# A change to a kernel

A Trainium2 kernel in raw Bass. Each change is traced through the code before it is run; then its result is given, and at the end why.

## The inputs

From the reference program:

~~~python
kernel_name = 'mk_cond_resid_d2_seqx_r2_b19722'
_drawn_inputs = setup_inputs
def setup_inputs(seed: int=0):
    np.random.seed(seed)
    _w = jnp.asarray
    def _rec_inputs():
        import jax
        import jax.numpy as jnp
        _rk = jax.random.key(seed)
        x = -0.000125 + 0.9999 * jax.random.normal(jax.random.fold_in(_rk, 1), (8, 512, 2048), jnp.float32)
        _lenS = 512 - jax.random.randint(jax.random.fold_in(_rk, 7), (8,), 0, max(1, 512 // 4) + 1, jnp.int32)
        _lenS2 = 512 - jax.random.randint(jax.random.fold_in(_rk, 8), (8,), 0, max(1, 512 // 4) + 1, jnp.int32)
        itok_B_3_7 = jax.random.randint(jax.random.fold_in(_rk, 11), (8,), 3, 8, jnp.int32)
        itok_B_0_23 = jax.random.randint(jax.random.fold_in(_rk, 12), (8,), 0, 24, jnp.int32)
        return (x, itok_B_3_7, itok_B_0_23)
    x, itok_B_3_7, itok_B_0_23 = _rec_inputs()
    def _L0_cond_setup():
        import jax, jax.numpy as jnp
        import numpy as np
        MAX_LORAS, OUT, IN = (8, 2048, 2048)
        B, S = (4, 1024)
        key = jax.random.key(seed)
        k1, k2, k3 = jax.random.split(key, 3)
        x = jax.random.normal(k1, (B, S, IN), dtype=jnp.float32)
        weight = jax.random.normal(k2, (MAX_LORAS, OUT, IN), dtype=jnp.float32) * 0.02
        adapter_ids = jax.random.randint(k3, (B,), 0, MAX_LORAS, dtype=jnp.int32)
        return {'x': x, 'weight': weight, 'adapter_ids': adapter_ids}
    _L0_cond_all = _L0_cond_setup()
    _L0_cond_in = {k: v for k, v in _L0_cond_all.items() if k in ('weight',)}
    del _L0_cond_all
    def _L1_cond_setup():
        import jax, jax.numpy as jnp
        import numpy as np
        R = 16
        ALPHA = 32
        SCALING = ALPHA / R
        SLOTS = 32
        IN_F = 2048
        OUT_F = 2048
        B, T = (8, 512)
        key = jax.random.key(seed)
        k1, k2, k3, k4, k5, k6 = jax.random.split(key, 6)
        x = jax.random.normal(k1, (B, T, IN_F), dtype=jnp.float32)
        adapter_mapping = jax.random.randint(k2, (B,), 0, SLOTS, dtype=jnp.int32)
        W = jax.random.normal(k3, (OUT_F, IN_F), dtype=jnp.float32) * 0.02
        b = jax.random.normal(k4, (OUT_F,), dtype=jnp.float32) * 0.02
        lora_As = jax.random.normal(k5, (SLOTS, IN_F, R), dtype=jnp.float32) * 0.02
        lora_Bs = jax.random.normal(k6, (SLOTS, R, OUT_F), dtype=jnp.float32) * 0.02
        return {'x': x, 'adapter_mapping': adapter_mapping, 'W': W, 'b': b, 'lora_As': lora_As, 'lora_Bs': lora_Bs}
    _L1_cond_all = _L1_cond_setup()
    _L1_cond_in = {k: v for k, v in _L1_cond_all.items() if k in ('W', 'b', 'lora_As', 'lora_Bs')}
    del _L1_cond_all
    return {'x': x, 'itok_B_3_7': itok_B_3_7, 'itok_B_0_23': itok_B_0_23, 'L0_cond_weight': _L0_cond_in['weight'], 'L1_cond_W': _L1_cond_in['W'], 'L1_cond_b': _L1_cond_in['b'], 'L1_cond_lora_As': _L1_cond_in['lora_As'], 'L1_cond_lora_Bs': _L1_cond_in['lora_Bs']}
def setup_inputs(seed=0):
    import zlib
    import numpy as np
    out = dict(_drawn_inputs(seed))
    spreads = {}
    factors = {'L1_cond_b': 5.385}
    for name, (base, spread) in spreads.items():
        noise = np.random.default_rng([zlib.crc32(name.encode()), seed]).standard_normal(out[name].shape)
        drawn = base * np.exp(spread * noise) if base else spread * noise
        out[name] = jnp.asarray(drawn.astype(out[name].dtype))
    for name, factor in factors.items():
        out[name] = (out[name] * factor).astype(out[name].dtype)
    return out
~~~

## The kernel

This version passes the check below. Parts that the changes do not touch are left out, as marked.

~~~python
from contextlib import ExitStack
import concourse.bass as bass
from concourse import mybir
P = 128
F32 = mybir.dt.float32
F32R = mybir.dt.float32r
I32 = mybir.dt.int32
ALU = mybir.AluOpType
ACT = mybir.ActivationFunctionType
LORA_SCALING = 32.0 / 16.0
A_SUM = [(2, 0, ALU.subtract), (0, 3, ALU.add), (2, 3, ALU.add), (0, None, None), (0, 1, ALU.add), (3, None, None),
         (1, 3, ALU.subtract)]
S6, S7, S1, S3, S4 = range(5)
B_SUM = [S6, S1, None, S3, None, S4, S7]
B_PLAIN = [None, None, 0, None, 3, None, None]
INTO = [((3, 1),), ((0, 1), (3, 1)), ((2, 1), (3, -1)), ((1, 1), (3, 1)), ((0, -1), (1, 1)), ((0, -1), (2, -1)),
        ((0, 1),)]
FIRST = [1, 3, 2, 0]
LAST = [6, 4, 5, 3]
BEGINS = [(S1, S4, S6), (S3,), (S7,), ()]
ADDS = [(), (S6,), (), (S1, S7)]
SUBTRACTS = [(), (), (S4,), (S3,)]
INNER = 7
IN_X = [True, False, True, False, True, True, False]
BEGIN = [True, True, False, False, False, False, True]
INNER_INTO = [0, 3, 1, 1, 3, 2, 0]
INNER_FIRST = [0, 2, 5, 1]
INNER_LAST = [6, 3, 5, 4]
PLACE = [0, 0, 0, 3, 1, 0, 2]
BANK_BEFORE = [2, 2, 2, 2, 2, 1, 3]
HAS_SUM = [False, True, True, False, True, True, False]
LOW_RANK = {(0, 4): 0, (0, 5): 4, (1, 4): 8, (1, 5): 12, (2, 0): 16, (2, 4): 20, (2, 5): 24, (3, 0): 28,
            (3, 4): 32, (3, 5): 36, (4, 0): 40, (4, 4): 44, (4, 5): 48, (5, 0): 52, (5, 5): 56, (6, 0): 60}
LOW_RANK_OF = [(3, 0), (1, 0), (1, 1), (3, 1), (0, 0), (2, 0), (2, 1), (0, 1)]
def build(nc, xT, ids0, ids1, w0T, w1T, bias, lora_a, lora_b, yT):
    NB, XC, _, KX, TOK = xT.shape
    ADAPTERS, NT, _, KT, _ = w0T.shape
    SLOTS, _, _, R = lora_a.shape
    HALF = KT // 2
    PARTS = 2
    NG = P // (2 * R)
    TILES = NB * NT
    Q = NT // 4
    OUTER = len(A_SUM)
    PER_GROUP = OUTER * INNER
    SEQ = (NB // 4) * PER_GROUP
    UNITS = OUTER * Q
    WL = 5
    BM = 7
    SPLITS = 2
    LOW = 4 * Q * 4
    XS = XC + 1
    WARM = 14
    def scratch(name, shape):
        return nc.dram_tensor(name, shape, F32, kind="Internal").ap()
    x1s = scratch("x1s", (NB, NT, P, TOK))
    xss = scratch("xss", (NB // 4, 5, 2, HALF, P, TOK))
    w1s = scratch("w1s", (PER_GROUP, Q, P, Q, P))
    hs = scratch("hs", (NB, P, TOK))
    bs = scratch("bs", (NB, 2, P, HALF * P))
    def x1_writes(n):
        quad = n % NT // HALF * 2 + n // NT % 4 // 2
        return 1 + len(BEGINS[quad] + ADDS[quad] + SUBTRACTS[quad])
    def x1_stores(n):
        return sum(x1_writes(i) for i in range(n % 2, n + 1, 2))
    def x_rows(b, c):
        place = (b * XC + c + XC - 1) % XS
        return slice(place * KX, (place + 1) * KX)
    def xc_sums(until):
        return sum(HAS_SUM[s % INNER] for s in range(until))
    def low_rank_tile(s):
        outer, j = divmod(s, INNER)
        first = LOW_RANK.get((outer % OUTER, j))
        return None if first is None else outer // OUTER * LOW + first
    def low_rank_place(i):
        group, e = divmod(i, LOW)
        quad, right = LOW_RANK_OF[e // HALF]
        row, m = divmod(e % HALF, Q)
        return group * 4 + quad % 2 * 2 + right, quad // 2 * HALF + e % HALF, quad, row * 2 + right, m
    with ExitStack() as ctx:
        def sem(name):
            return ctx.enter_context(nc.semaphore(name))
        bias_sb = ctx.enter_context(nc.sbuf_tensor("bias_sb", [P, NT], F32))
        ids_sb = ctx.enter_context(nc.sbuf_tensor("ids_sb", [1, 2, NB], I32))
        banks = [ctx.enter_context(nc.psum_tensor(f"bank{i}", [P, TOK], F32)) for i in range(8)]
        with ExitStack() as first:
            def sb1(name, shape, dt=F32):
                return first.enter_context(nc.sbuf_tensor(name, shape, dt))
            q_raw = [sb1(f"q_raw{i}", [P, 2, HALF, P]) for i in range(3)]
            sb1("q_rest", [P, 1920 - KX * TOK])
            x_raw = sb1("x_raw", [P, XS * KX, TOK])
# ... lines 92 to 108 left out
        with ExitStack() as second:
            def sb2(name, shape, dt=F32):
                return second.enter_context(nc.sbuf_tensor(name, shape, dt))
# ... lines 112 to 127 left out
        bank_y, bank_x = banks[0:4], banks[4:8]
# ... lines 129 to 149 left out
        a_hi_done = sem("a_hi_done")
        a_ready = sem("a_ready")
        b_loaded = sem("b_loaded")
        b_hi_done = sem("b_hi_done")
        b_ready = sem("b_ready")
# ... lines 155 to 159 left out
        b_stored = sem("b_stored")
# ... lines 161 to 168 left out
        bm_loaded = [sem(f"bm_loaded{i}") for i in range(BM)]
        low_rank_done = sem("low_rank_done")
# ... lines 171 to 179 left out
        acc_free = sem("acc_free")
        W_FIRST = [(0, 0), (1, 0), (0, 1), (1, 1), (0, 2), (0, 3), (1, 2), (1, 3)]
        def w_parts(n):
            return 2 * PARTS if n < 2 else PARTS
        def w_ks(n, part):
            size = KT // w_parts(n)
            return slice(part * size, (part + 1) * size)
        def w_count(n, part):
            if n < 2:
                return W_FIRST.index((n, part)) + 1
            return len(W_FIRST) + (n - 2) * PARTS + part + 1
        def w_done(n):
            return w_count(n, w_parts(n) - 1)
        def unit_quads(u):
            return [quad for quad in A_SUM[u // Q][:2] if quad is not None]
        def q_sum_count(u, step):
            return sum(len(unit_quads(i)) - 1 + 4 for i in range(u)) + (step > 0) * (len(unit_quads(u)) - 1) + (
                0, 0, 2, 3, 4)[step]
        def q_load_count(u, buf):
            return sum((v + i) % 3 == buf for v in range(u + 1) for i in range(len(unit_quads(v))))
        def piece(u, which):
            return q_raw[u % 3][:, which // 2, which % 2 * Q:(which % 2 + 1) * Q]
        def place_of(group, quad, i):
            return group * 4 + quad % 2 * 2 + i % 2, quad // 2 * HALF + i // 2 * Q
        C_LOADS = {4: (3, 3), 7: (3, 1), 11: (3, 2), 14: (0, 0), 16: (0, 3), 19: (0, 1), 22: (0, 2),
                   25: (1, 0), 28: (1, 2), 31: (1, 1), 34: (1, 3), 37: (2, 0), 40: (2, 2), 43: (2, 1), 46: (2, 3)}
        q_store = [[(0, 0), (6, 1), (5, 3)], [(1, 3), (4, 2)], [(2, 0)], [(3, 1)]]
        Q_STORES = [3, 5, 6, 7]
        block = ctx.enter_context(nc.Block())
        @block.sync
        def _(sp):
            def load_x_first(c):
                sp.dma_start(x_raw[:, x_rows(0, c)], xT[0, c]).then_inc(x_first[c], 16)
            sp.dma_start(ids_sb[:, 0, :], ids0).then_inc(ids0_loaded, 16)
            for c in range(2):
                load_x_first(c)
            sp.wait_ge(ids0_loaded, 16)
            for b in range(NB):
                adapter = sp.value_load(ids_sb[0:1, 0, b:b + 1], min_val=0, max_val=ADAPTERS - 1)
                for t in range(NT):
                    n = b * NT + t
                    s = n % 2
                    for i, (first_n, part) in enumerate(W_FIRST if n == 0 else ()):
                        ks = w_ks(first_n, part)
                        sp.dma_start(w_raw[first_n][:, ks], w0T[bass.ds(adapter, 1), first_n, :, ks]
                                     .rearrange("a p k o -> (a p) k o")).then_inc(w_first[first_n][part], 16)
                        for c in ((), (2,), (3,), (), (4, 5), (6, 7), (), ())[i]:
                            load_x_first(c)
                    if n >= 2:
                        sp.wait_ge(w_ready, w_done(n - 2))
                        for part in range(PARTS):
                            ks = w_ks(n, part)
                            sp.dma_start(w_raw[s][:, ks], w0T[bass.ds(adapter, 1), t, :, ks]
                                         .rearrange("a p k o -> (a p) k o")).then_inc(w_loaded[s][part], 16)
                    if n == 1:
                        sp.dma_start(ids_sb[:, 1, :], ids1).then_inc(ids1_loaded, 16)
                        sp.dma_start(bias_sb[:], bias).then_inc(bias_loaded, 16)
            def load_bm(i):
                b, o = low_rank_place(i)[0:2]
                sp.dma_start(bm[i % BM][:].bitcast(F32), bs[b, o // HALF, :, o % HALF * P:(o % HALF + 1) * P]
                             ).then_inc(bm_loaded[i % BM], 16)
            def load_hm(i):
                place = i // NT % 2
                sp.dma_start(hm[place][:].bitcast(F32), hs[low_rank_place(i)[0]]).then_inc(hm_loaded[place], 16)
            sp.wait_ge(q_stored, UNITS * INNER * 16)
            sp.wait_ge(x1_sum, TILES - NT + KX)
            for s in range(SEQ):
                for m in range(Q):
                    n = s * Q + m
                    if n >= WL:
                        sp.wait_ge(acc_done, n - WL + 1)
                    sp.dma_start(wl[n % WL][:, 1].bitcast(F32), w1s[s % PER_GROUP, m]).then_inc(wl_loaded[n % WL], 16)
                    if n == 2 * WL:
                        sp.wait_ge(b_stored, NB * 2 * 16)
                        for i in range(BM):
                            load_bm(i)
                        load_hm(0)
                        load_hm(NT)
                    old = low_rank_tile((n - WL) // Q) if n >= WL else None
                    if old is not None:
                        i = old + (n - WL) % Q
                        sp.wait_ge(low_rank_done, i + 1)
                        if i + BM < 2 * LOW:
                            load_bm(i + BM)
                        if (i + 1) % NT == 0 and i + 1 + NT < 2 * LOW:
                            sp.wait_ge(h_stored, NB * 16)
                            load_hm(i + 1 + NT)
            b, t = place_of(SEQ // PER_GROUP - 1, 0, INNER_INTO[INNER - 1])
            for m in range(1, Q, 2):
                sp.wait_ge(acc_free, (SEQ - 1) * Q + m + 1)
                sp.dma_start(yT[b, t + m], c0[:, INNER_INTO[INNER - 1], m]).then_inc(y0_last, 16)
            sp.wait_ge(y0_last, Q // 2 * 16)
        @block.gpsimd
        def _(pool):
            def load_x(b, c):
                pool.dma_start(x_raw[:, x_rows(b, c)], xT[b, c]).then_inc(x_loaded[c], 16)
            def load_a(b):
                slot = pool.value_load(ids_sb[0:1, 1, b:b + 1], min_val=0, max_val=SLOTS - 1)
                pool.dma_start(a_raw[:], lora_a[bass.ds(slot, 1)]
                               .rearrange("s p k r -> (s p) k r")).then_inc(a_loaded, 16)
            def load_b(b, half):
                if 2 * b + half > 0:
                    pool.wait_ge(b_ready, 2 * b + half)
                slot = pool.value_load(ids_sb[0:1, 1, b:b + 1], min_val=0, max_val=SLOTS - 1)
                for copy in range(P // R):
                    pool.dma_start(b_raw[copy * R:(copy + 1) * R, :],
                                   lora_b[bass.ds(slot, 1), :, half * HALF * P:(half + 1) * HALF * P]
                                   .rearrange("s r n -> (s r) n")).then_inc(b_loaded, 16)
            def store_b(b, half):
                pool.wait_ge(b_ready, 2 * b + half + 1)
                pool.dma_start(bs[b, half], b_mix[:].bitcast(F32)).then_inc(b_stored, 16)
            def store_h(b):
                pool.wait_ge(h_ready, (b + 1) * (NG // 2))
                pool.dma_start(hs[b], h_mix[:].bitcast(F32)).then_inc(h_stored, 16)
            def load_q(u):
                for i, quad in enumerate(unit_quads(u)):
                    buf = (u + i) % 3
                    for row in range(2):
                        tile = quad // 2 * HALF + row * Q + u % Q
                        ks = slice(quad % 2 * HALF, quad % 2 * HALF + HALF)
                        pool.dma_start(q_raw[buf][:, row], w1T[tile, :, ks]).then_inc(q_loaded[buf], 16)
            def store_q(u, step):
                if step == 0:
                    pool.wait_ge(q_loaded[u % 3], q_load_count(u, u % 3) * 2 * 16)
                pool.wait_ge(q_added, q_sum_count(u, step + 1))
                for j, which in q_store[step]:
                    pool.dma_start(w1s[u // Q * INNER + j, u % Q], piece(u, which)).then_inc(q_stored, 16)
            def load_xq(outer, q):
                group, o = divmod(outer, OUTER)
                row, right = q // 2 * Q, q % 2
                if B_SUM[o] is None:
                    source = x1s[group * 4 + B_PLAIN[o] % 2 * 2 + right,
                                 B_PLAIN[o] // 2 * HALF + row:B_PLAIN[o] // 2 * HALF + row + Q]
                else:
                    source = xss[group, B_SUM[o], right, row:row + Q]
                pool.dma_start(xq[q][:], source.rearrange("t p n -> p t n")).then_inc(xq_loaded[q], 16)
            def load_c(group, quad, i):
                b, t = place_of(group, quad, i)
                pool.dma_start(c_sum[quad][:, i], x1s[b, t:t + Q].rearrange("t p n -> p t n")
                               ).then_inc(c_loaded[quad][i], 16)
            def wl_lo(n):
                pool.wait_ge(wl_hi_done, n + 1)
                w = wl[n % WL]
                pool.tensor_tensor(w[:, 1], w[:, 1].bitcast(F32), w[:, 0].bitcast(F32), ALU.subtract
                                   ).then_inc(wl_ready, 1)
# ... lines 325 to 330 left out
            for b in range(NB):
                for t in range(NT):
                    n = b * NT + t
                    s = n % 2
                    quad = t // HALF * 2 + b % 4 // 2
                    pool.wait_ge(x1_sum, n + 1)
                    if n == TILES - 1:
                        load_c(0, 3, 0)
                    pool.dma_start(x1s[b, t], x1_raw[s][:]).then_inc(x1_stored[s], 16)
                    for i in BEGINS[quad]:
                        pool.dma_start(xss[b // 4, i, b % 2, t % HALF], x1_raw[s][:]).then_inc(x1_stored[s], 16)
                    for i in ADDS[quad]:
                        pool.dma_start(xss[b // 4, i, b % 2, t % HALF], x1_raw[s][:],
                                       accum_op=ALU.add).then_inc(x1_stored[s], 16)
                    for i in SUBTRACTS[quad]:
                        negatives += 1
                        pool.wait_ge(x1_neg_done, negatives)
                        pool.dma_start(xss[b // 4, i, b % 2, t % HALF], x1_neg[s][:],
                                       accum_op=ALU.add).then_inc(x1_stored[s], 16)
                    if t % KX == KX - 1:
                        next_b, next_c = divmod(b * XC + t // KX + XS, XC)
                        if next_b < NB:
                            load_x(next_b, next_c)
                    if t in (0, 6):
                        load_b(b, t // 6)
                    if t in (4, 10):
                        store_b(b, t // 10)
                    if t == 3 and b < NB - 1:
                        pool.wait_ge(a_ready, (b + 1) * NG)
                        load_a(b + 1)
                    if t == 1 and b > 0:
                        store_h(b - 1)
                    if n < UNITS * 4:
                        u, step = divmod(n, 4)
                        store_q(u, step)
                        if step == 1 and u + 1 < UNITS:
                            pool.wait_ge(q_stored, u * INNER * 16)
                            load_q(u + 1)
# ... lines 369 to 380 left out
            for n in range(3, SEQ * Q + 13):
# ... lines 382 to 384 left out
                outer, j = divmod(s, INNER)
                if step == 3 and s >= 0:
                    if outer < SEQ // INNER - 1 and j in (3, 4, 5):
                        pool.wait_ge(xc_ready, (s + 2) * SPLITS)
                        for q in ((1, 3), (0,), (2,))[j - 3]:
                            load_xq(outer + 1, q)
                if n == 10:
                    store_h(NB - 1)
                if n == 17:
                    pool.wait_ge(h_stored, NB * 16)
                    pool.wait_ge(b_stored, NB * 2 * 16)
                    for i in range(2):
                        pool.wait_ge(x1_stored[i], x1_stores(TILES - 2 + i) * 16)
                if n in C_LOADS:
                    load_c(0, *C_LOADS[n])
                if step == 1 and s >= 1:
                    for done, load in ((s - 1, False), (s - 3, True)):
                        if not 0 <= done < SEQ:
                            continue
                        done_outer, done_j = divmod(done, INNER)
                        group, o = divmod(done_outer, OUTER)
                        i = INNER_INTO[done_j]
                        for quad, _ in INTO[o]:
                            if LAST[quad] == o and INNER_LAST[i] == done_j:
                                b, t = place_of(group, quad, i)
                                if load and group == 0:
                                    pool.wait_ge(y_stored[quad][i], 16)
                                    load_c(1, quad, i)
                                if not load and done < SEQ - 1:
                                    pool.wait_ge(acc_free, (done + 1) * Q)
                                    pool.dma_start(yT[b, t:t + Q].rearrange("t p n -> p t n"), c_sum[quad][:, i]
                                                   ).then_inc(y_stored[quad][i], 16)
            for quad in range(4):
                for i in range(4):
                    last = LAST[quad] == OUTER - 1 and INNER_LAST[i] == INNER - 1
                    pool.wait_ge(y_stored[quad][i], (1 if last else 2) * 16)
        @block.scalar
        def _(act):
            def w_hi_part(n, part):
                s = n % 2
                if n < 2:
                    act.wait_ge(w_first[n][part], 16)
                else:
                    act.wait_ge(w_loaded[s][part], n // 2 * 16)
                ks = w_ks(n, part)
                act.activation(w_hi[s][:, ks], w_raw[s][:, ks], ACT.Copy).then_inc(w_hi_done, 1)
            def x_hi_part(b, c):
                if b == 0:
                    act.wait_ge(x_first[c], 16)
                else:
                    act.wait_ge(x_loaded[c], b * 16)
                act.activation(x_hi[:, c * KX:(c + 1) * KX, :], x_raw[:, x_rows(b, c), :],
                               ACT.Copy).then_inc(x_hi_done, 1)
            def a_hi(b):
                act.wait_ge(a_loaded, (b + 1) * 16)
                for g in range(NG):
                    act.activation(a_mix[:, :, g, 0:R], a_raw[:], ACT.Copy).then_inc(a_hi_done, 1)
            def h_hi(b):
                act.wait_ge(h_done, b + 1)
                if b > 0:
                    act.wait_ge(h_stored, b * 16)
                act.activation(h_mix[:], h_sum[:], ACT.Copy).then_inc(h_hi_done, 1)
            def b_hi(b, half):
                act.wait_ge(b_loaded, (2 * b + half + 1) * 16 * (P // R))
                if b + half > 0:
                    act.wait_ge(b_stored, (2 * b + half) * 16)
                act.activation(b_mix[:], b_raw[:], ACT.Copy, scale=LORA_SCALING).then_inc(b_hi_done, 1)
            def x1_hi_part(n):
                s = n % 2
                act.wait_ge(x1_sum, n + 1)
                if n >= 2:
                    old_b, old_t = divmod(n - 2, NT)
                    if old_t < NT - 1:
                        act.wait_ge(h_part, old_b * (NT - 1) + old_t + 1)
                    else:
                        act.wait_ge(h_done, old_b + 1)
                act.activation(x1_hi[s][:], x1_raw[s][:], ACT.Copy).then_inc(x1_hi_done, 1)
                if n % NT >= HALF:
                    act.wait_ge(x1_stored[s], x1_stores(n - 2) * 16)
                    act.activation(x1_neg[s][:], x1_raw[s][:], ACT.Copy, scale=-1.0).then_inc(x1_neg_done, 1)
            def wl_hi(n):
                act.wait_ge(wl_loaded[n % WL], (n // WL + 1) * 16)
                if n >= WL:
                    act.wait_ge(acc_done, n - WL + 1)
                act.activation(wl[n % WL][:, 0], wl[n % WL][:, 1].bitcast(F32), ACT.Copy).then_inc(wl_hi_done, 1)
            def xc_hi(s, h):
                ks = slice(h * (Q // SPLITS), (h + 1) * (Q // SPLITS))
                place = PLACE[s % INNER]
                if s >= 2:
                    act.wait_ge(acc_done, (s - 1) * Q)
                if HAS_SUM[s % INNER]:
                    act.wait_ge(term_done, xc_sums(s) * SPLITS + h + 1)
                else:
                    act.wait_ge(xq_loaded[place], (s // INNER + 1) * 16)
                act.activation(xc[s % 2][:, 0, ks], xq[place][:, ks], ACT.Copy).then_inc(xc_hi_done, 1)
            for c in range(XC):
                x_hi_part(0, c)
# ... lines 482 to 488 left out
            for b in range(NB):
                for t in range(NT):
# ... lines 491 to 508 left out
                    if n == TILES - 4:
                        act.wait_ge(x1_sum, TILES - HALF + KX)
                        for h in range(SPLITS):
                            xc_hi(0, h)
# ... lines 513 to 517 left out
            for n in range(3, SEQ * Q):
                s, m = divmod(n, Q)
                wl_hi(n)
                if m >= 2 and s + 1 < SEQ:
                    xc_hi(s + 1, m - 2)
                if n == 4:
                    h_hi(NB - 1)
            b, t = place_of(SEQ // PER_GROUP - 1, 0, INNER_INTO[INNER - 1])
            for m in range(0, Q, 2):
# ... lines 527 to 530 left out
        def _(dve):
            def w_lo_part(n, part):
                s = n % 2
                ks = w_ks(n, part)
                dve.wait_ge(w_hi_done, w_count(n, part))
                dve.tensor_tensor(w_lo[s][:, ks], w_raw[s][:, ks], w_hi[s][:, ks].bitcast(F32),
                                  ALU.subtract).then_inc(w_ready, 1)
            def x_lo_part(b, c):
                ks = slice(c * KX, (c + 1) * KX)
                dve.wait_ge(x_hi_done, b * XC + c + 1)
                dve.tensor_tensor(x_lo[:, ks, :], x_raw[:, x_rows(b, c), :], x_hi[:, ks, :].bitcast(F32),
                                  ALU.subtract).then_inc(x_ready, 1)
            def a_lo(b):
                for g in range(NG):
                    dve.wait_ge(a_hi_done, b * NG + g + 1)
                    dve.tensor_tensor(a_mix[:, :, g, R:2 * R], a_raw[:], a_mix[:, :, g, 0:R].bitcast(F32),
                                      ALU.subtract).then_inc(a_ready, 1)
            def h_lo(b):
                dve.wait_ge(h_hi_done, b + 1)
                for g in range(1, NG, 2):
                    rows = slice(g * 2 * R, (g + 1) * 2 * R)
                    dve.tensor_tensor(h_mix[rows, :], h_sum[rows, :], h_mix[rows, :].bitcast(F32),
                                      ALU.subtract).then_inc(h_ready, 1)
            def b_lo(b, half):
                dve.wait_ge(b_hi_done, 2 * b + half + 1)
                dve.scalar_tensor_tensor(out=b_mix[P // 2:P, :], in0=b_raw[P // 2:P, :], scalar=LORA_SCALING,
                                         in1=b_mix[P // 2:P, :].bitcast(F32), op0=ALU.mult,
                                         op1=ALU.subtract).then_inc(b_ready, 1)
            def add_low_rank(i, bank):
                b, o, quad, inner, m = low_rank_place(i)
                dve.wait_ge(low_rank_done, i + 1)
                dve.wait_ge(c_loaded[quad][inner], (i // LOW + 1) * 16)
                tile = c_sum[quad][:, inner, m]
                dve.scalar_tensor_tensor(out=tile, in0=bank[:], scalar=bias_sb[:, o:o + 1], in1=tile, op0=ALU.add,
                                         op1=ALU.add).then_inc(low_rank_added, 1)
            def sum_q(u, step):
                a = [piece(u, which) for which in range(4)]
# ... lines 568 to 574 left out
                if step == 1:
# ... lines 576 to 578 left out
                    dve.wait_ge(q_added, q_sum_count(u, 1) + 1)
                    dve.tensor_tensor(a[2], a[0], a[2], ALU.subtract).then_inc(q_added, 1)
                if step == 2:
                    dve.wait_ge(q_added, q_sum_count(u, 2))
                    dve.tensor_tensor(a[0], a[3], a[0], ALU.subtract).then_inc(q_added, 1)
                if step == 3:
                    dve.wait_ge(q_added, q_sum_count(u, 3))
                    dve.tensor_tensor(a[1], a[1], a[0], ALU.subtract).then_inc(q_added, 1)
            def add_terms(s, h):
                if s >= SEQ or not HAS_SUM[s % INNER]:
                    return
                j, loads = s % INNER, (s // INNER + 1) * 16
                ks = slice(h * (Q // SPLITS), (h + 1) * (Q // SPLITS))
                into = xq[PLACE[j]][:, ks]
                if j == 1:
                    dve.wait_ge(xq_loaded[1], loads)
                    dve.wait_ge(xc_ready, (s - 1) * SPLITS + h + 1)
                    dve.tensor_tensor(into, xq[1][:, ks], into, ALU.subtract).then_inc(term_done, 1)
                if j in (2, 4):
                    dve.wait_ge(xq_loaded[3], loads)
                    dve.wait_ge(xc_ready, (s - 1) * SPLITS + h + 1)
                    dve.tensor_tensor(into, xq[3][:, ks], into, ALU.subtract).then_inc(term_done, 1)
                if j == 5:
                    dve.wait_ge(xq_loaded[2], loads)
                    dve.tensor_tensor(into, xq[2][:, ks], into, ALU.subtract).then_inc(term_done, 1)
            def xc_lo(s, h):
                if s >= SEQ:
                    return
                ks = slice(h * (Q // SPLITS), (h + 1) * (Q // SPLITS))
                dve.wait_ge(xc_hi_done, s * SPLITS + h + 1)
                dve.tensor_tensor(xc[s % 2][:, 1, ks], xq[PLACE[s % INNER]][:, ks], xc[s % 2][:, 0, ks].bitcast(F32),
                                  ALU.subtract).then_inc(xc_ready, 1)
            dve.memset(x_lo[:, KT - 2:].bitcast(F32), 0.0).then_inc(zeros_ready, 1)
            for c in range(XC):
# ... lines 613 to 622 left out
            for b in range(NB):
                for t in range(NT):
# ... lines 625 to 638 left out
                    dve.tensor_tensor(x1_lo[s][:], x1_raw[s][:], x1_hi[s][:].bitcast(F32),
                                      ALU.subtract).then_inc(x1_ready, 1)
                    if t == NT - 1 and b < NB - 1:
                        x_lo_part(b + 1, XC - 1)
# ... lines 643 to 655 left out
            for h in range(SPLITS):
                xc_lo(1, h)
            h_lo(NB - 1)
            for h in range(SPLITS):
                add_terms(2, h)
            dve.wait_ge(bias_loaded, 16)
            for s in range(SEQ):
                outer, j = divmod(s, INNER)
                group, o = divmod(outer, OUTER)
                i = INNER_INTO[j]
                bank = bank_x if IN_X[j] else bank_y
                first_low = low_rank_tile(s)
                for m in range(Q):
                    dve.wait_ge(acc_done, s * Q + m + 1)
                    if s > 0:
                        dve.wait_ge(acc_free, (s - 1) * Q + m + 1)
                    for quad, sign in INTO[o]:
                        tile = c_sum[quad][:, i, m]
                        if m == 0 and FIRST[quad] == o and INNER_FIRST[i] == j:
                            dve.wait_ge(c_loaded[quad][i], (group + 1) * 16)
                        if sign > 0:
                            op = dve.tensor_tensor(tile, bank[m][:], tile, ALU.add)
                        else:
                            op = dve.tensor_tensor(tile, tile, bank[m][:], ALU.subtract)
                    op.then_inc(acc_free, 1)
                    if first_low is not None:
                        dve.wait_ge(acc_free, s * Q + m + 1)
                        add_low_rank(first_low + m, bank_y[m])
                    if s > 0 and m in (0, 1):
                        xc_lo(s + 1, m)
                    if m == Q - 1 and s > 0:
                        for h in range(SPLITS):
                            add_terms(s + 2, h)
        @block.tensor
        def _(pe):
            def add_h(n):
                b, t, s = n // NT, n % NT, n % 2
                pe.wait_ge(x1_ready, n + 1)
                if t == 0:
                    pe.wait_ge(a_ready, (b + 1) * NG)
                    if b > 0:
                        pe.wait_ge(h_ready, b * (NG // 2))
                a_k = a_mix[:, t, :, :].rearrange("p q r -> p (q r)")
                pe.matmul(h_sum[:], a_k, x1_hi[s][:], start=(t == 0), stop=False)
                mm = pe.matmul(h_sum[:], a_k, x1_lo[s][:], start=False, stop=(t == NT - 1))
                mm.then_inc(h_done if t == NT - 1 else h_part, 1)
            def add_first(n, k):
                b, t, s = n // NT, n % NT, n % 2
                size = KT // w_parts(n)
                if k % size == 0:
                    pe.wait_ge(w_ready, w_count(n, k // size))
                if t == 0 and k % KX == 0:
                    pe.wait_ge(x_ready, b * XC + k // KX + 1)
                pe.matmul(sums[s][:], w_hi[s][:, k, :], x_hi[:, k, :], start=(k == 0), stop=False)
                pe.matmul(sums[s][:], w_hi[s][:, k, :], x_lo[:, k, :], start=False, stop=False)
                mm = pe.matmul(sums[s][:], w_lo[s][:, k, :], x_hi[:, k, :], start=False, stop=(k == KT - 1))
                if k == KT - 1:
                    mm.then_inc(tile_done, 1)
                elif t == NT - 1 and k % KX == KX - 1:
                    mm.then_inc(x_free, 1)
            pe.wait_ge(zeros_ready, 1)
            for i in range(WARM):
                mm = pe.matmul(banks[7][:], x_lo[:, KT - 2, 0:P], x_lo[:, KT - 1, :], start=(i == 0),
                               stop=(i == WARM - 1))
            mm.then_inc(zeros_used, 1)
            for b in range(NB):
                for t in range(NT):
                    n = b * NT + t
                    s = n % 2
                    if n >= 2:
                        pe.wait_ge(x1_sum, n - 1)
                        for k in range(KT):
                            add_first(n, k)
                    if n == 1:
# ... lines 730 to 733 left out
                        for i in range(2):
                            for k in range(HALF, KT):
                                add_first(i, k)
                    if n > 0:
                        add_h(n - 1)
            for s in range(SEQ):
                outer, j = divmod(s, INNER)
                bank = bank_x if IN_X[j] else bank_y
                first_low, before = low_rank_tile(s), low_rank_tile(s - 1)
                for m in range(Q):
                    n = s * Q + m
                    w, x = wl[n % WL], xc[s % 2]
                    if s >= BANK_BEFORE[j]:
                        pe.wait_ge(acc_free, (s - BANK_BEFORE[j]) * Q + m + 1)
                    if s == 1 and m == 2:
                        pe.wait_ge(h_ready, NB * (NG // 2))
                    if j in (1, 6) and before is not None:
                        pe.wait_ge(low_rank_added, before + m + 1)
                    pe.wait_ge(wl_hi_done, n + 1)
                    for p, (w_part, x_part) in enumerate(((0, 0), (1, 0), (0, 1)) if m == 0 else
                                                         ((0, 0), (0, 1), (1, 0))):
                        if w_part == 1:
                            pe.wait_ge(wl_ready, n + 1)
                        for k in range(Q):
                            if m == 0 and k % (Q // SPLITS) == 0 and p != 1:
                                pe.wait_ge((xc_hi_done, xc_ready)[x_part], s * SPLITS + k // (Q // SPLITS) + 1)
                            mm = pe.matmul(bank[m][:], w[:, w_part, k, :], x[:, x_part, k, :],
                                           start=(p == 0 and k == 0 and BEGIN[j]), stop=(p == 2 and k == Q - 1),
                                           skip_group_check=not BEGIN[j])
                    mm.then_inc(acc_done, 1)
                    if n == 0:
                        add_h(TILES - 1)
                    if first_low is not None:
                        i = first_low + m
                        if j == 5 and before is not None:
                            pe.wait_ge(low_rank_added, before + m + 1)
                        elif s > 0:
                            pe.wait_ge(acc_free, (s - 1) * Q + m + 1)
                        pe.wait_ge(hm_loaded[i // NT % 2], (i // NT // 2 + 1) * 16)
                        pe.wait_ge(bm_loaded[i % BM], (i // BM + 1) * 16)
                        pe.matmul(bank_y[m][:], bm[i % BM][:], hm[i // NT % 2][:], start=True, stop=True
                                  ).then_inc(low_rank_done, 1)
def kernel(x, itok_B_3_7, itok_B_0_23, L0_cond_weight, L1_cond_W, L1_cond_b, L1_cond_lora_As, L1_cond_lora_Bs):
    import numpy as np
    import concourse.bacc as bacc
    from concourse.bass_utils import run_bass_kernel_spmd
    nb, tok, d = x.shape
    nt, kt, kx = d // P, d // P, 2
    c = np.ascontiguousarray
    arrays = {
        "xT": c(x.reshape(nb, tok, kt // kx, kx, P).transpose(0, 2, 4, 3, 1)),
        "ids0": c(itok_B_3_7.reshape(1, nb)),
        "ids1": c(itok_B_0_23.reshape(1, nb)),
        "w0T": c(L0_cond_weight.reshape(-1, nt, P, kt, P).transpose(0, 1, 4, 3, 2)),
        "w1T": c(L1_cond_W.reshape(nt, P, kt, P).transpose(0, 3, 2, 1)),
        "bias": c(L1_cond_b.reshape(nt, P).T),
        "lora_a": c(L1_cond_lora_As.reshape(-1, kt, P, L1_cond_lora_As.shape[2]).transpose(0, 2, 1, 3)),
        "lora_b": c(L1_cond_lora_Bs),
    }
    nc = bacc.Bacc("TRN2", target_bir_lowering=False, num_devices=1, dynamic_dma_scratch_size=4096)
    args = [nc.dram_tensor(name, a.shape, mybir.dt.from_np(a.dtype), kind="ExternalInput").ap()
            for name, a in arrays.items()]
    yT = nc.dram_tensor("yT", (nb, nt, P, tok), F32, kind="ExternalOutput").ap()
    build(nc, *args, yT)
    r = run_bass_kernel_spmd(nc, [arrays], core_ids=[0])
    return c(r.results[0]["yT"].reshape(nb, d, tok).transpose(0, 2, 1))
~~~

## The check

Each version is built for the chip and then run in the instruction-level simulator with its race detector on. The run must end, and the outputs must be finite and agree with the reference within bounds. A version can fail by a data race, a semaphore race, a deadlock, NaN or inf, wrong values, a read of memory that it has not written, or a refusal by the build. The simulator fills memory that was never written with NaN and refuses most reads of bytes that still belong to an earlier tile.

## Change 1, to the kernel above

~~~diff
--- before.py
+++ after.py
@@ -39,6 +39,8 @@
     HALF = KT // 2
     PARTS = 2
     NG = P // (2 * R)
+    A_HI = NG + NG // 2
+    ROWS = P // 2
     TILES = NB * NT
     Q = NT // 4
     OUTER = len(A_SUM)
@@ -57,7 +59,7 @@
     xss = scratch("xss", (NB // 4, 5, 2, HALF, P, TOK))
     w1s = scratch("w1s", (PER_GROUP, Q, P, Q, P))
     hs = scratch("hs", (NB, P, TOK))
-    bs = scratch("bs", (NB, 2, P, HALF * P))
+    bs = scratch("bs", (NB, 2, HALF // 2, P, P))
     def x1_writes(n):
         quad = n % NT // HALF * 2 + n // NT % 4 // 2
         return 1 + len(BEGINS[quad] + ADDS[quad] + SUBTRACTS[quad])
@@ -234,10 +236,10 @@
                     if n == 1:
                         sp.dma_start(ids_sb[:, 1, :], ids1).then_inc(ids1_loaded, 16)
                         sp.dma_start(bias_sb[:], bias).then_inc(bias_loaded, 16)
-            def load_bm(i):
-                b, o = low_rank_place(i)[0:2]
-                sp.dma_start(bm[i % BM][:].bitcast(F32), bs[b, o // HALF, :, o % HALF * P:(o % HALF + 1) * P]
-                             ).then_inc(bm_loaded[i % BM], 16)
+            def load_bm(pair):
+                b, o = low_rank_place(2 * pair)[0:2]
+                sp.dma_start(bm[pair % BM][:].bitcast(F32), bs[b, o // HALF, o % HALF // 2]
+                             ).then_inc(bm_loaded[pair % BM], 16)
             def load_hm(i):
                 place = i // NT % 2
                 sp.dma_start(hm[place][:].bitcast(F32), hs[low_rank_place(i)[0]]).then_inc(hm_loaded[place], 16)
@@ -250,17 +252,17 @@
                         sp.wait_ge(acc_done, n - WL + 1)
                     sp.dma_start(wl[n % WL][:, 1].bitcast(F32), w1s[s % PER_GROUP, m]).then_inc(wl_loaded[n % WL], 16)
                     if n == 2 * WL:
-                        sp.wait_ge(b_stored, NB * 2 * 16)
+                        sp.wait_ge(b_stored, NB * 4 * 16)
                         for i in range(BM):
                             load_bm(i)
                         load_hm(0)
                         load_hm(NT)
                     old = low_rank_tile((n - WL) // Q) if n >= WL else None
-                    if old is not None:
+                    if old is not None and (n - WL) % 2 == 1:
                         i = old + (n - WL) % Q
                         sp.wait_ge(low_rank_done, i + 1)
-                        if i + BM < 2 * LOW:
-                            load_bm(i + BM)
+                        if i // 2 + BM < LOW:
+                            load_bm(i // 2 + BM)
                         if (i + 1) % NT == 0 and i + 1 + NT < 2 * LOW:
                             sp.wait_ge(h_stored, NB * 16)
                             load_hm(i + 1 + NT)
@@ -279,15 +281,19 @@
                                .rearrange("s p k r -> (s p) k r")).then_inc(a_loaded, 16)
             def load_b(b, half):
                 if 2 * b + half > 0:
-                    pool.wait_ge(b_ready, 2 * b + half)
+                    pool.wait_ge(b_ready, (2 * b + half) * 2)
                 slot = pool.value_load(ids_sb[0:1, 1, b:b + 1], min_val=0, max_val=SLOTS - 1)
                 for copy in range(P // R):
                     pool.dma_start(b_raw[copy * R:(copy + 1) * R, :],
                                    lora_b[bass.ds(slot, 1), :, half * HALF * P:(half + 1) * HALF * P]
                                    .rearrange("s r n -> (s r) n")).then_inc(b_loaded, 16)
             def store_b(b, half):
-                pool.wait_ge(b_ready, 2 * b + half + 1)
-                pool.dma_start(bs[b, half], b_mix[:].bitcast(F32)).then_inc(b_stored, 16)
+                pool.wait_ge(b_ready, (2 * b + half + 1) * 2)
+                for i in range(2):
+                    rows = slice(i * ROWS, (i + 1) * ROWS)
+                    pool.dma_start(bs[b, half, :, rows].rearrange("q p n -> p q n"),
+                                   b_mix[rows, :].bitcast(F32).rearrange("p (q i n) -> p q i n", i=2, n=P)[:, :, i]
+                                   ).then_inc(b_stored, 16)
             def store_h(b):
                 pool.wait_ge(h_ready, (b + 1) * (NG // 2))
                 pool.dma_start(hs[b], h_mix[:].bitcast(F32)).then_inc(h_stored, 16)
@@ -356,7 +362,7 @@
                     if t in (4, 10):
                         store_b(b, t // 10)
                     if t == 3 and b < NB - 1:
-                        pool.wait_ge(a_ready, (b + 1) * NG)
+                        pool.wait_ge(a_ready, (b + 1) * (NG // 2))
                         load_a(b + 1)
                     if t == 1 and b > 0:
                         store_h(b - 1)
@@ -392,7 +398,7 @@
                     store_h(NB - 1)
                 if n == 17:
                     pool.wait_ge(h_stored, NB * 16)
-                    pool.wait_ge(b_stored, NB * 2 * 16)
+                    pool.wait_ge(b_stored, NB * 4 * 16)
                     for i in range(2):
                         pool.wait_ge(x1_stored[i], x1_stores(TILES - 2 + i) * 16)
                 if n in C_LOADS:
@@ -439,6 +445,8 @@
                 act.wait_ge(a_loaded, (b + 1) * 16)
                 for g in range(NG):
                     act.activation(a_mix[:, :, g, 0:R], a_raw[:], ACT.Copy).then_inc(a_hi_done, 1)
+                for g in range(1, NG, 2):
+                    act.activation(a_mix[:, :, g, R:2 * R], a_raw[:], ACT.Copy).then_inc(a_hi_done, 1)
             def h_hi(b):
                 act.wait_ge(h_done, b + 1)
                 if b > 0:
@@ -447,7 +455,7 @@
             def b_hi(b, half):
                 act.wait_ge(b_loaded, (2 * b + half + 1) * 16 * (P // R))
                 if b + half > 0:
-                    act.wait_ge(b_stored, (2 * b + half) * 16)
+                    act.wait_ge(b_stored, (2 * b + half) * 2 * 16)
                 act.activation(b_mix[:], b_raw[:], ACT.Copy, scale=LORA_SCALING).then_inc(b_hi_done, 1)
             def x1_hi_part(n):
                 s = n % 2
@@ -541,21 +549,23 @@
                 dve.tensor_tensor(x_lo[:, ks, :], x_raw[:, x_rows(b, c), :], x_hi[:, ks, :].bitcast(F32),
                                   ALU.subtract).then_inc(x_ready, 1)
             def a_lo(b):
-                for g in range(NG):
-                    dve.wait_ge(a_hi_done, b * NG + g + 1)
+                dve.wait_ge(a_hi_done, (b + 1) * A_HI)
+                for g in range(0, NG, 2):
                     dve.tensor_tensor(a_mix[:, :, g, R:2 * R], a_raw[:], a_mix[:, :, g, 0:R].bitcast(F32),
                                       ALU.subtract).then_inc(a_ready, 1)
             def h_lo(b):
                 dve.wait_ge(h_hi_done, b + 1)
                 for g in range(1, NG, 2):
-                    rows = slice(g * 2 * R, (g + 1) * 2 * R)
+                    rows = slice(g * 2 * R, g * 2 * R + R)
                     dve.tensor_tensor(h_mix[rows, :], h_sum[rows, :], h_mix[rows, :].bitcast(F32),
                                       ALU.subtract).then_inc(h_ready, 1)
             def b_lo(b, half):
                 dve.wait_ge(b_hi_done, 2 * b + half + 1)
-                dve.scalar_tensor_tensor(out=b_mix[P // 2:P, :], in0=b_raw[P // 2:P, :], scalar=LORA_SCALING,
-                                         in1=b_mix[P // 2:P, :].bitcast(F32), op0=ALU.mult,
-                                         op1=ALU.subtract).then_inc(b_ready, 1)
+                for first in range(0, P, ROWS):
+                    rows = slice(first, first + R)
+                    dve.scalar_tensor_tensor(out=b_mix[rows, :], in0=b_raw[rows, :], scalar=LORA_SCALING,
+                                             in1=b_mix[rows, :].bitcast(F32), op0=ALU.mult,
+                                             op1=ALU.subtract).then_inc(b_ready, 1)
             def add_low_rank(i, bank):
                 b, o, quad, inner, m = low_rank_place(i)
                 dve.wait_ge(low_rank_done, i + 1)
@@ -678,9 +688,10 @@
                         else:
                             op = dve.tensor_tensor(tile, tile, bank[m][:], ALU.subtract)
                     op.then_inc(acc_free, 1)
-                    if first_low is not None:
+                    if first_low is not None and m % 2 == 1:
                         dve.wait_ge(acc_free, s * Q + m + 1)
-                        add_low_rank(first_low + m, bank_y[m])
+                        for i in (m - 1, m):
+                            add_low_rank(first_low + i, bank_y[i])
                     if s > 0 and m in (0, 1):
                         xc_lo(s + 1, m)
                     if m == Q - 1 and s > 0:
@@ -692,7 +703,7 @@
                 b, t, s = n // NT, n % NT, n % 2
                 pe.wait_ge(x1_ready, n + 1)
                 if t == 0:
-                    pe.wait_ge(a_ready, (b + 1) * NG)
+                    pe.wait_ge(a_ready, (b + 1) * (NG // 2))
                     if b > 0:
                         pe.wait_ge(h_ready, b * (NG // 2))
                 a_k = a_mix[:, t, :, :].rearrange("p q r -> p (q r)")
@@ -763,16 +774,19 @@
                     mm.then_inc(acc_done, 1)
                     if n == 0:
                         add_h(TILES - 1)
-                    if first_low is not None:
+                    if first_low is not None and m % 2 == 1:
                         i = first_low + m
                         if j == 5 and before is not None:
                             pe.wait_ge(low_rank_added, before + m + 1)
                         elif s > 0:
                             pe.wait_ge(acc_free, (s - 1) * Q + m + 1)
                         pe.wait_ge(hm_loaded[i // NT % 2], (i // NT // 2 + 1) * 16)
-                        pe.wait_ge(bm_loaded[i % BM], (i // BM + 1) * 16)
-                        pe.matmul(bank_y[m][:], bm[i % BM][:], hm[i // NT % 2][:], start=True, stop=True
-                                  ).then_inc(low_rank_done, 1)
+                        pair = i // 2
+                        pe.wait_ge(bm_loaded[pair % BM], (pair // BM + 1) * 16)
+                        for half in range(2):
+                            rows = slice(half * ROWS, (half + 1) * ROWS)
+                            pe.matmul(bank_y[m - 1 + half][:], bm[pair % BM][rows], hm[i // NT % 2][rows],
+                                      start=True, stop=True).then_inc(low_rank_done, 1)
 def kernel(x, itok_B_3_7, itok_B_0_23, L0_cond_weight, L1_cond_W, L1_cond_b, L1_cond_lora_As, L1_cond_lora_Bs):
     import numpy as np
     import concourse.bacc as bacc
~~~

### Trace

1. Hunks in diff order.
- New constants `A_HI`, `ROWS`.
- `bs` becomes (NB, 2, HALF//2, P, P).
- `load_bm` loads by pair from `bs[b, o // HALF, o % HALF // 2]`.
- SP: `b_stored` wait becomes NB*4*16; `bm` reloads only at odd `n - WL`.
- Pool: `b_ready` waits doubled; `store_b` is two DMAs by row half; `a_ready` wait uses NG//2; `b_stored` wait at n == 17 doubled.
- ACT: `a_hi` adds copies into columns R:2R of odd g; `b_hi` wait doubled.
- DVE: `a_lo` on even g only; `h_lo` on R rows; `b_lo` on rows 0:16 and 64:80; `add_low_rank` twice at odd m.
- PE: `a_ready` wait; two 64-row matmuls into `bank_y[m-1]` and `bank_y[m]` at odd m.

2. Numbers: NB=8, NT=KT=16, HALF=8, R=16, NG=4, A_HI=6, ROWS=64, Q=4, LOW=64, BM=7, WL=5. The declarations of `a_mix`, `b_mix`, `h_mix`, `bm`, `hm` are left out; only their uses are traced.

3. Does the hi/lo product still add up? Columns of `a_mix` by 16: g0 hi, lo; g1 hi, hi; g2 hi, lo; g3 hi, hi. `add_h` sums over `x1_hi` and `x1_lo`, so `h_sum` rows 0:16 hold Ahi·x, 16:32 Alo·x, 32:48 and 48:64 Ahi·x, and 64:128 repeat this. `h_hi` rounds every row; `h_lo` turns rows 32:48 and 96:112 into the remainder. `b_hi` rounds all eight copies; `b_lo` turns rows 0:16 and 64:80 into the remainder. Per 64-row half:
- rows 0:16: hi(Ahi·x)·Blo
- rows 16:32: hi(Alo·x)·Bhi
- rows 32:48: lo(Ahi·x)·Bhi
- rows 48:64: hi(Ahi·x)·Bhi

The sum is the full product with each main term once; only second-order terms are dropped. Values agree.

4. `bs` layout. `p (q i n) -> p q i n` over 1024 columns gives q=4, i=2, n=128, so tile index within the half is 2q+i. DMA i writes rows i*64:(i+1)*64 of `bs[b, half, q]` from tile 2q+i. Both DMAs together cover all 128 rows of all four q. The SBUF side keeps partitions in dim 0 and steps inside the row. For pair p, `low_rank_place(2p)`: every LOW_RANK start is a multiple of 4, so e is even, e%HALF even, o even; tile 2p+1 has the same b and o+1. Pair 3: e=6, quad 3, o=14, reads `bs[b,1,3]`, top half tile 14, bottom half tile 15. `bias_sb[:, o]` in `add_low_rank` follows each i separately.

5. `a_hi_done`: 4+2=6 per b, wait (b+1)*6: 6, then 48 at b=7. `a_ready`: 2 per b; Pool and PE wait (b+1)*2. Can `load_a(b+1)` overwrite `a_raw` under the new ACT reads? `a_ready` rises after `dve.wait_ge(a_hi_done, (b + 1) * A_HI)`, so all six copies are complete; that same chain orders PE's read of the ACT-written columns. The new copies write bytes disjoint from the four before them. Overwrite of `a_mix` for b+1 against PE's `add_h` reads rests on the call site of `a_hi`, which is left out; the new copies follow the old ones inside the same function and so stand behind any wait placed before the call. Could `a_hi(b+1)` increments meet the wait for b? They need `a_loaded` for b+1, which needs `a_ready` for b. No ambiguity.

6. `b_ready`: 2 per (b, half). `store_b(0,0)` waits 2, `store_b(0,1)` waits 4, last waits 32 = 16 calls × 2. `load_b(0,1)` waits 2, which covers both DVE reads of `b_raw` and, through `b_hi_done`, the ACT read. The two `b_lo` instructions touch disjoint rows, each with both inputs starting on one partition (0 or 64). `h_lo` starts at 32 and 96 with 16 rows, two increments per b, matching NG//2.

7. `b_stored`: two DMAs now share it per call. The DMA page of the Trainium skill warns that partial counts are ambiguous with two DMAs in flight. `b_hi` waits (2b+half)*32: 32 for (0,1), 480 for (7,1), each the total of all stores issued so far; the next store needs `b_ready`, which comes after this `b_hi`. SP and Pool wait 8*4*16=512, the grand total. Every wait is a full count.

8. SP reloads. `n - WL` odd means m odd since Q=4. First: tile first=0, m=1, i=1, wait `low_rank_done` ≥ 2, both matmuls of pair 0 done, then `load_bm(7)` into slot 0. i=3 waits 4, loads pair 8 into slot 1. Last load: i//2=56, pair 63; pairs total 64, so the bound fits. PE waits (pair//7+1)*16 on slot pair%7: pair 7 waits 32, pair 63 slot 0 waits 160 = loads 0,7,…,63, ten of them. Each load on a slot is issued after the previous one was consumed. `load_hm` fires at (i+1)%16==0, i odd, still reached: i=15 waits 16 and loads `hm[0]` for 32. The first reload is s=4, n=22 > 10, after the initial loads.

9. `low_rank_done` is now raised by matmuls on two row tiles, partitions 0:64 and 64:128. DVE waits i+1 singly. The TensorE page states matmuls start and end in program order also across row tiles, so count i+1 names matmul i. The two write different banks, which the PSUM page requires of different row tiles that write at the same time. `lhsT` and `rhs` start on the same partition; output starts at 0 with 128 partitions. Legality of a 64-row tile at row 64 for the left-out dtype cannot be settled from the printed lines.

10. PSUM hazards. All LOW_RANK keys have j in 0, 4, 5, where IN_X is true, so neighbouring main matmuls write `bank_x`. Before writing `bank_y[m-1]`, `bank_y[m]`: for j=4, PE waits `acc_free` ≥ (s-1)*4+m+1, covering DVE's reads of both banks at j=3; at s=4, m=1 that is 14. For j=0 the same with j=6. For j=5 after a j=4 tile, `low_rank_added` ≥ before+m+1 covers before+m-1 as well. For (5,5), `before` is None: the last DVE reads of `bank_y` were at j=3, covered by the later `acc_free` count; `low_rank_added` of j=0 was waited at j=1. Next writers j=1 and j=6 wait before+m+1 per bank and have BEGIN true. The matmul just before a pair writes `bank_x[m]`; the one after writes `bank_x[m+1]`, at j=5 after a j=4 step `bank_x[0]`, or, at j=1 and j=6, `bank_y[0]`, while the last pair writes banks 2 and 3, and it waits on `low_rank_added`.

11. DVE read-after-write on `c_sum`. At odd m, `wait_ge(acc_free, s*Q+m+1)` covers m-1 and m; the two adds hit different tiles. Does a later op on the same tile lack a wait? Example s=4 (i=3): tile 0 is `c_sum[3][:,0,0]`, next touched at j=6, behind `acc_done` of a PE step that waited on `low_rank_added`. For (3,4), first=32: quad 0, inner 0, next use at j=6, again behind PE. For (2,0), first=16: quad 1, inner 1; outer 2 writes quads 2 and 3 only. Moving even tiles one m later keeps them within the same s.

12. Deadlock? DVE at m=1 waits for `low_rank_done`, which PE issues after `acc_done` of m=1, needing only step s-1 work from DVE, an `hm` load and a `bm` load seven pairs ahead. At j=6, m=0 PE needs before+1, given by DVE at j=5, m=1. `xc_lo(s+1, 1)` follows those adds, whose matmuls precede step s+1 on PE. No cycle.

13. Weighing. No count, index or term disagrees. The riskiest new access is the pair of row-tile matmuls writing two `bank_y` banks, closed by `pe.wait_ge(acc_free, (s - 1) * Q + m + 1)` and `pe.wait_ge(low_rank_added, before + m + 1)` with odd m. Residual risks are a build refusal of the 64-row operands, or stricter treatment of row-tile ordering by the race detector. The forecast is a pass.

Verdict before the run: it passes the check (chance of passing: 80 in 100).

### Result

The version failed with a data race.

~~~text
RaceCondition: Single-core race (core 0)
WRITE(c3) without proper synchronization with prior op READ(c3) that updates y_stored3_1 to 16, but this WRITE only waited on y_stored3_1 >= 0. The prior op is SDMA packets on SWDGE queue 0 (qPoolDynamic) engines 0,1,2,3,4,5,6,7,8,9,10,11,12,13,14,15 (#1006 on engine 0).
Prior Instruction I-4464 :  PL DMACopy wait:S[acc_free]>=100 out=[dt.float32@yT_set+3670016:[[512, 128], [65536, 4], [1, 512]]] in=[dt.float32@c3_set+2048:[[8192, 128], [512, 4], [1, 512]]] queue=qPoolDynamic mode=Copy oob_is_err=True cce_op=AluOpType.bypass single_packet=False ant_dge_precooked=False  update:S[y_stored3_1]+=16
Current Instruction I-10853 : DVE TensorTensor out=[dt.float32@c3_set+3072:[[8192, 128], [1, 512]]] in=[dt.float32@bank6_set:[[512, 128], [1, 512]], dt.float32@c3_set+3072:[[8192, 128], [1, 512]]] op=AluOpType.add  update:S[acc_free]++1
~~~

## Trying a fix

The message: an SWDGE read of `c3` (I-4464, `acc_free` >= 100, raising `y_stored3_1` to 16) is unordered with DVE's I-10853. 100 is (24+1)*4, so the read is the store of `c_sum[3][:, 1]` after s=24, the last step with inner 1 in quad 3. I-10853 adds bank6, `bank_x[2]`, into `c3` at 3072 = (1*4+2)*512: inner 1, m=2. But s=25 and s=26, which also use `bank_x`, belong to inner 3 and 2. Change 1's `for i in (m - 1, m):` rebinds the `i` set by `i = INNER_INTO[j]`. After m=1, `i` is 1, so m=2 and m=3 address inner 1, already being stored. Every low-rank step is exposed to this, so sums can go astray too. A repair must leave the outer `i` intact; an extra wait would keep the wrong address. The other printed loops do not reuse an overwritten index.

~~~diff
--- before.py
+++ after.py
@@ -691,6 +691,6 @@
                     if first_low is not None and m % 2 == 1:
                         dve.wait_ge(acc_free, s * Q + m + 1)
-                        for i in (m - 1, m):
-                            add_low_rank(first_low + i, bank_y[i])
+                        for low_m in (m - 1, m):
+                            add_low_rank(first_low + low_m, bank_y[low_m])
                     if s > 0 and m in (0, 1):
                         xc_lo(s + 1, m)
~~~

With its own name `low_m`, the pair loop leaves `i` at `INNER_INTO[j]` for m=2 and m=3, so s=25 and s=26 write inner 3 and 2 and no longer touch the tiles being stored. No count, wait or space changes. What remains is whatever the early stop hid: the values of the regrouped low-rank product, the 64-row matmuls, and the late stores. The recounted waits hold, so a pass is likely. Chance of passing: 88 in 100.

The patched version passed the check.

The pass confirms that the rebound index was the fault; the patched version was not run on a chip. The patch cures it and gives up neither an overlap nor a part of the change. The try's "the last step with inner 1 in quad 3" holds for the first group only: s=73 is the second group's. The declaration of `c_sum` is left out, but the message bears out that `c3` is `c_sum[3]`: I-4464 stores from `c3` to `yT` at 3670016 = (3*16+8)*65536, that is b=3, t=8, which is `place_of(0, 3, 1)`.

## Why change 1 failed

A Python `for` loop opens no scope of its own: its variable is a name of the enclosing function and keeps its last value after the loop. `i = INNER_INTO[j]` is set once per `s`, outside `for m in range(Q)`. Before the change nothing rebound it, and the wait on `c_loaded` guarded the reuse of each stored slice.

A chip would be harmed too (not run). `LOW_RANK` steps have j = 0, 4, 5, where `INNER_INTO` is 0, 3, 2. In all 32 such steps the m=2 and m=3 sums land in the wrong slice, whatever the timing.

The trace in hindsight. Step 1 reduced the hunk to "`add_low_rank` twice at odd m" and dropped the loop variable, so `i` was not listed as a touched name. Step 11 then wrote "Example s=4 (i=3)", assuming that `i` holds for all four m. It traced the tiles inside `add_low_rank`, and did not follow `c_sum[quad][:, i, m]` at m=2. Running s=4 by hand through m=2 gives i=1 instead of 3. Step 13's "No count, index or term disagrees" is therefore false.

Step 11 has a second slip: for (3,4), "quad 0, inner 0, next use at j=6". `INTO[3]` writes quads 1 and 3 only, so the next use is s=28 (o=4, j=0). The row-tile matmuls that step 13 ranked riskiest also stand in the patched version, which passed the check.

To carry over. When a change adds a `for` loop or an assignment inside an existing loop body, check whether its variable is already bound in that function and read again, later in the same trip or on a later one, before it is reset. Follow the code to that read with the rebound value.
